# A change to a kernel

A Trainium2 kernel in raw Bass. Each change is traced through the code before it is run; then its result is given, and at the end why.

## The inputs

From the reference program:

~~~python
kernel_name = 'mk_cond_resid_d1_seqx_r4_586c96'
~~~

The reference program's inputs, by name, type and shape:

~~~text
x: float32 [128, 64, 1024]
cond_512: float32 [128, 128]
L0_cond_weights: float32 [4, 64, 64, 3]
L0_cond_biases: float32 [4, 64]
L0_cond_mod_w: float32 [4, 64, 128]
L0_cond_mod_b: float32 [4, 64]
~~~

## The kernel

This version passes the check below. Parts that the changes do not touch are left out, as marked.

~~~python
from contextlib import ExitStack
import concourse.bass as bass
from concourse import mybir
ALU = mybir.AluOpType
ACT = mybir.ActivationFunctionType
F32 = mybir.dt.float32
F32R = mybir.dt.float32r
B = 128
C = 64
NG = 4
NGR = B // NG
NC = NG * C
Q = 2
NQ = B // Q
H = 256
XW = H + 2
EC = 32
XR = 3
XH = 3
TR = 2
YR = 2
NP = 4
NX = 9
JUNK = 12
EPS = 1e-8 * (C * 9)
PROLOGUE = [(0, 0), (0, 1), (0, 2), (0, 3), (0, 4), (0, 5), (0, 6), (1, 0), (1, 1)]
FIRST = [[(1, 2), (1, 3)], [(1, 4), (1, 5), (1, 6)], [(2, 0), (2, 1)], [(2, 2), (2, 3), (3, 0), (3, 1)]]
SLOTS = [[(1, 4), (1, 5), (1, 6)], [(2, 2)], [(2, 3)], [(3, 0), (3, 1)]]
S0, W0, W1, S2, W2, W3, W4 = range(7)
PARTS = [slice(S0, W1 + 1), slice(S2, W3 + 1)]
XO, XE0, XO1 = range(3)
def units_of(b):
    g, i = divmod(b, NG)
    return [(g + d, u) for d, u in (SLOTS if g else FIRST)[i] if g + d < NGR]
ORDER = PROLOGUE + [x for b in range(B) for x in units_of(b)]
PLACE = {x: n for n, x in enumerate(ORDER)}
def build(nc, xin, xe, cw, a2, b1, q3, ed, wt2, wt, m2, m301, eye, out, oute):
    with ExitStack() as ctx:
        def sb(name, shape, dt=F32):
            return ctx.enter_context(nc.sbuf_tensor(name, shape, dt))
        def sem(name):
            return ctx.enter_context(nc.semaphore(name))
        X = sb("X", [128, XR, Q, 4, XW])
        xh = sb("xh", [128, XH, Q, 3, XW], F32R)
        xl = sb("xl", [128, XH, Q, 3, XW], F32R)
        T = sb("T", [128, TR, Q, 2, H])
        Wf = sb("Wf", [128, 2, 7, 128])
        W = sb("W", [128, 2, 7, 2, 2, 2, 128], F32R)
        M = sb("M", [128, 2, 2, 128], F32R)
# ... lines 50 to 56 left out
        ID = sb("ID", [128, 2, 128])
# ... lines 58 to 66 left out
        E = sb("E", [128, 4, 3, 128])
        MS = sb("MS", [128, 2 * 128 + 8])
        EYE = sb("EYE", [128, 128])
        S = sb("S", [128, 4, B])
        DD = sb("DD", [128, 4, B])
        RR = sb("RR", [128, 4, B])
# ... lines 73 to 82 left out
        XE = sb("XE", [128, B, 8])
        EP = sb("EP", [128, B, 3])
        ZE = sb("ZE", [128, EC, 7])
        Y = sb("Y", [128, EC, 12])
        U = sb("U", [128, EC, 10])
        HH = sb("HH", [128, EC, 10])
# ... lines 89 to 93 left out
        WT = Tw[0:64, 0:768].rearrange("p (l t m) -> p l t m", l=4, t=3)
        A2f = Tw[:, 768:1280]
        Cf = Tw[:, 1280:1792].rearrange("p (d m) -> p d m", d=4)
        SQ = X[0:64, XR - 1].rearrange("p q e k -> p (q e k)")[:, 0:1536].rearrange("p (l t m) -> p l t m", l=4, t=3)
        M301 = flat3(Wf, 0, 384)
        eyes = [EYE[:]] + [flat3(Wf, a, a + 128) for a in (384, 512, 640)]
        ST = MS[:, 128:256]
        BB = MS[:, 256:264].rearrange("p (k l) -> p k l", k=2)
        b1w = flat(b1s, 0, 4 * C).rearrange("p (s c) -> p s c", s=4)
        B1hw, B1lw = (t[:].rearrange("p a v b -> p (a v b)") for t in (B1h, B1l))
        XS = flat(b1s, 0, 8 * EC).rearrange("p (b n) -> p b n", n=8)
        XB = flat(b1s, 8 * EC, 15 * EC).rearrange("p (b n) -> p b n", n=7)
        Y2 = flat(RR, 0, 10 * EC).rearrange("p (b n) -> p b n", n=10)
        def psum(name):
            return ctx.enter_context(nc.psum_tensor(name, [128, 512], F32))
        pg = [psum(f"pg{i}") for i in range(NP)]
        pe_ = psum("pe")
        py = [psum(f"py{i}") for i in range(YR)]
        ps = psum("ps")
        pm = ps[:, 0:H]
        RP = pe_[:, 128:512].rearrange("p (l b) -> p l b", l=3)
        kp = pe_[0:64, 128:256]
        scales = {2: pg[3][:, 0:128], 3: pg[2][:, 0:128], 0: ps[:, 0:128], 1: ps[:, 128:256]}
        s_in = {n: sem("i_" + n) for n in ("m2", "m301", "wt2", "wt", "q3", "a2", "cw", "b1", "ed", "xe", "eye")}
        s_x = [sem(f"x{i}") for i in range(XR)]
        s_st = [sem(f"st{i}") for i in range(TR)]
        s_w = [sem("w0"), sem("w1")]
        s_w0, s_w1 = sem("w00"), sem("w01")
        s_h0, s_l0, s_sa = sem("h0"), sem("l0"), sem("sa")
        s_xh, s_xl = sem("xh"), sem("xl")
        s_s, s_cd = sem("s"), sem("cd")
        s_a, s_ae, s_p, s_y, s_eo = (sem(n) for n in ("a", "ae", "p", "y", "eo"))
        s_c, s_ce = sem("c"), sem("ce")
        s_q3f, s_q3h, s_q3l = sem("q3f"), sem("q3h"), sem("q3l")
        s_q2h, s_q2l, s_gh, s_gl, s_wh, s_wl = (sem(n) for n in ("q2h", "q2l", "gh", "gl", "wh", "wl"))
        s_id = sem("id")
        s_e, s_ed = sem("e"), sem("ed")
        s_a2, s_cl, s_b1d = sem("a2l"), sem("cl"), sem("b1d")
        s_pp, s_ch, s_eps, s_ms, s_sq, s_ss, s_rr, s_sc, s_k0, s_b1, s_j, s_ey, s_vh, s_vl, s_k = (
            sem(n) for n in ("pp", "ch", "eps", "ms", "sq", "ss", "rr", "sc", "k0", "b1", "j", "ey", "vh", "vl", "k"))
        PP_S2, PP_E2, PP_S3, PP_S01, PP_B1, PP_E, PP_K1, PP_K2, PP_K3 = range(1, 10)
        SC_S3, SC_D32, SC_D21, SC_D, SC_K2, SC_K3, SC_CV = range(1, 8)
        K_A2, K_B1, K_C, K_K1 = 1, 2, 3, 4
        AT = {2: 0, 0: 1, 1: 2, 3: 3}
        L = {0: 0, 1: 1, 3: 2, 2: 3}
        r32 = lambda ap: ap.bitcast(F32)
        def bc(ap, n):
            return ap.unsqueeze(2).to_broadcast([ap.shape[0], ap.shape[1], n])
        def bc2(ap, n):
            return ap.rearrange("p (a b) -> p a b", a=2).unsqueeze(2).to_broadcast([ap.shape[0], 2, n * C, 2])
        def split_mm(eng, o, wh_, wl_, rh, rl, first, last, onto=False):
            eng.matmul(o, wh_, rh, start=first, stop=False, skip_group_check=onto)
            eng.matmul(o, wh_, rl, start=False, stop=False, skip_group_check=onto)
            return eng.matmul(o, wl_, rh, start=False, stop=last, skip_group_check=onto)
        def lone_mm(eng, o, wh_, wl_, r, first, last):
            eng.matmul(o, wh_, r, start=first, stop=False)
            return eng.matmul(o, wl_, r, start=False, stop=last)
        def lone_low(eng, h, f):
            return eng.tensor_tensor(h, f, r32(h), ALU.subtract)
        gs = lambda ap, g: ap[:, g * NG:(g + 1) * NG]
        bank = lambda ap, v: ap[:, 0:256 * v].rearrange("p (a v m) -> p a v m", a=2, v=v)
        cols = lambda ap: ap.rearrange("p a (m b) -> p a m b", b=2) if len(ap.shape) == 3 else ap.rearrange(
            "p a v (m b) -> p a (v m) b", b=2)
        cnt = lambda g, u: PLACE[g, u] + 1
        q3b = lambda: q3s[:].rearrange("p v o -> p (v o)").unsqueeze(2).to_broadcast([128, 2 * C, 2])
        q3d = lambda g, a: D32[:, g * NG + 2 * a:g * NG + 2 * a + 2].unsqueeze(1).to_broadcast([128, 2 * C, 2])
        taps_of = lambda g, t, k: W[:, g % 2, PARTS[k], t, :, 0].rearrange("p v a m -> p a v m")
        lo, hi = slice(0, 64), slice(64, 128)
        crossed = lambda g: 16 * (NX * (g // 2 + 1) - (3 if g == NGR - 1 else 0))
        block = ctx.enter_context(nc.Block())
        @block.sync
        def _(sp):
            for n, dst, src in (("m2", MS[:], m2),
                                ("m301", M301, m301),
                                ("q3", q3s[:], q3.rearrange("p (k o) -> p k o", k=2)),
                                ("b1", b1w, b1.rearrange("p (s c) -> p s c", s=4)),
                                ("a2", A2f, a2)):
                sp.dma_start(dst, src).then_inc(s_in[n], 16)
            def load(n):
                if n == XR - 1:
                    sp.wait_ge(s_pp, PP_E)
                if n >= XR:
                    sp.wait_ge(s_xl, n - XR + 1)
                sp.dma_start(X[:, n % XR, :, 0:2], xin[n * Q:(n + 1) * Q].rearrange("b p e k -> p b e k")
                             ).then_inc(s_x[n % XR], 16)
            def store(n):
                sp.wait_ge(s_y, Q * (n + 1))
                sp.dma_start(out[n * Q:(n + 1) * Q].rearrange("b p e k -> p b e k"), T[:, n % TR]
                             ).then_inc(s_st[n % TR], 16)
            def cross(g, k):
                w = r32(W[:, g % 2])
                sp.wait_ge(s_wh, 3 * g + k + 1)
                sp.wait_ge(s_wl, 3 * g + k + 1)
                a = slice(0 if g else 1, 2)
                if k == 0:
                    sp.dma_start(w[hi, S0:W1 + 1, :, a, 1], w[lo, S0:W1 + 1, :, a, 0]).then_inc(s_w[g % 2], 16)
                    sp.dma_start(w[lo, S0, :, a, 1], w[hi, W0, :, a, 0]).then_inc(s_w[g % 2], 16)
                    sp.dma_start(w[lo, W1, :, a, 1], w[hi, W0, :, a, 0]).then_inc(s_w[g % 2], 16)
                elif k == 1:
                    sp.dma_start(w[hi, S2:W3 + 1, :, a, 1], w[lo, S2:W3 + 1, :, a, 0]).then_inc(s_w[g % 2], 16)
                    sp.dma_start(w[lo, W2, :, a, 1], w[hi, W1, :, a, 0]).then_inc(s_w[g % 2], 16)
                    sp.dma_start(w[lo, W3:W4 + 1, :, a, 1], w[hi, W2:W3 + 1, :, a, 0]).then_inc(s_w[g % 2], 16)
                else:
                    sp.dma_start(w[lo, W4, :, a, 0], r32(M[lo, :, a])).then_inc(s_w[g % 2], 16)
                    sp.dma_start(w[hi, W4, :, a, 1], r32(M[lo, :, a])).then_inc(s_w[g % 2], 16)
                    sp.dma_start(w[lo, S2, :, a, 1], r32(M[hi, :, a])).then_inc(s_w[g % 2], 16)
            load(0)
            for n, dst, src in (("cw", Cf, cw.rearrange("p (d m) -> p d m", d=4)),
                                ("ed", E[:], ed.rearrange("p (l t m) -> p l t m", l=4, t=3))):
                sp.dma_start(dst, src).then_inc(s_in[n], 16)
            sp.wait_ge(s_k0, K_B1)
            for p in (lo, hi):
                sp.dma_start(r32(B1dh[p, :]), r32(B1hw[lo, 2 * C:11 * C])).then_inc(s_b1d, 16)
            sp.wait_ge(s_b1, 1)
            for p in (lo, hi):
                sp.dma_start(r32(B1dl[p, :]), r32(B1lw[lo, 2 * C:11 * C])).then_inc(s_b1d, 16)
            load(1)
            load(2)
            sp.dma_start(XE[:], xe).then_inc(s_in["xe"], 16)
            w = r32(W[:, 0])
            sp.wait_ge(s_h0, 1)
            sp.wait_ge(s_l0, 1)
            sp.dma_start(w[hi, S0:W1 + 1, :, 0, 1], w[lo, S0:W1 + 1, :, 0, 0]).then_inc(s_w0, 16)
            sp.dma_start(w[lo, S0, :, 0, 1], w[hi, W0, :, 0, 0]).then_inc(s_w0, 16)
            sp.dma_start(w[lo, W1, :, 0, 1], w[hi, W0, :, 0, 0]).then_inc(s_w1, 16)
            for k in range(3):
                cross(0, k)
# ... lines 221 to 243 left out
            for i in range(TR):
                sp.wait_ge(s_st[i], 16 * (len(range(i, NQ, TR)) + (Q - 1 if i == n % TR else 0)))
            sp.wait_ge(s_eo, 16)
        @block.tensor
        def _(pe):
            def taps(b, o, e, js, onto=False):
                g, i = divmod(b, NG)
                n, q = divmod(b, Q)
                for k, (j, start, stop) in enumerate(js):
                    w = [W[:, g % 2, j, t, i // 2].rearrange("p r (o b) -> p (r o) b", b=2)[:, :, i % 2]
                         for t in range(2)]
                    m = split_mm(pe, o, w[0], w[1], xh[:, n % XH, q, e, k:k + H], xl[:, n % XH, q, e, k:k + H], start, stop, onto)
                return m
            def conv_shared(b):
                g, i = divmod(b, NG)
                n, q = divmod(b, Q)
                if b == 0:
                    pe.wait_ge(s_h0, 2)
                    pe.wait_ge(s_l0, 2)
                    pe.wait_ge(s_w0, 16 * 2)
                    pe.wait_ge(s_vh, 2)
                    pe.wait_ge(s_vl, 2)
                elif i == 0 or b == Q:
                    pe.wait_ge(s_wh, 3 * g + 2)
                    pe.wait_ge(s_wl, 3 * g + 2)
                    pe.wait_ge(s_w[g % 2], crossed(g))
                if b == B - NG:
                    pe.wait_ge(s_vh, 3)
                    pe.wait_ge(s_vl, 3)
                if q == 0:
                    pe.wait_ge(s_xh, n + 1)
                    pe.wait_ge(s_xl, n + 1)
                if b:
                    pe.wait_ge(s_ae, b)
                taps(b, pm, XO, ((S0, True, False), (S2, False, False), (W4, False, True))).then_inc(s_a, 1)
            def conv_rest(b):
                pe.wait_ge(s_ae, b + 1)
                if b == 0:
                    pe.wait_ge(s_w1, 16)
                o = py[b % YR]
                taps(b, o[:, H:2 * H], XO1, ((W1, False, False), (W3, False, True)), True)
                taps(b, o[:, 0:H], XE0, ((W0, False, False), (W2, False, False), (W4, False, True)), True).then_inc(s_p, 1)
            def unit(g, u):
                n = PLACE[g, u]
                o = [bank(pg[n % NP], 1)[:, :, 0]] if u in (1, 6) else [bank(pg[n % NP], 2)[:, :, v] for v in range(2)]
                if n >= NP:
# ... lines 290 to 294 left out
                    else:
                        pe.wait_ge(s_ce, n - NP + 1)
                def a_(p, d):
                    return [t[:, 256 * p + 128 * d:256 * p + 128 * d + 128] for t in (A2h, A2l)]
                def b_(o, v, p, first, last):
                    if p < 2:
                        w = [t[:, 2 * v - p + 1].rearrange("p r i -> p (r i)") for t in (B1h, B1l)]
                        return split_mm(pe, o, *w, Q2h[:, :, p], Q2l[:, :, p], first, last)
                    w = [t[:, (0, 4 * C, 7 * C)[v - 1]:(2 * C, 6 * C, 9 * C)[v - 1]] for t in (B1dh, B1dl)]
                    return lone_mm(pe, o, *w, Q2h[:, :, 2], first, last)
                def c_(o, v, p, first, last):
                    d = v - p
                    if p < 3:
                        return split_mm(pe, o, Ch[:, d, :], Cl[:, d, :], Gh[:, :, p], Gl[:, :, p], first, last)
                    return lone_mm(pe, o, Ch[:, 2 + d, :], Cl[:, 2 + d, :], Gh[:, :, 3], first, last)
# ... lines 310 to 344 left out
                elif u == 5:
# ... lines 346 to 350 left out
                    m = c_(o[1], 3, 3, False, True)
                else:
                    m = c_(o[0], 4, 3, True, True)
                m.then_inc(s_c, 1)
            def edge(c, k):
                pe.wait_ge(s_ed, 5 * c + k + 1)
# ... lines 357 to 363 left out
                elif k == 2:
                    for t in range(3):
                        m = pe.matmul(pe_[:, 0:8 * EC], E[:, 2, t, :], U[:, :, t:t + 8], start=t == 0, stop=t == 2)
                else:
                    for t in range(3):
                        m = pe.matmul(pe_[:, 0:3 * EC], E[:, 3, t, :], XB[:, :, t:t + 5:2], start=t == 0, stop=t == 2)
# ... lines 370 to 373 left out
            def scale(l, w):
                return pe.matmul(scales[l], w, ST, start=True, stop=True)
            def energy(o, l):
                for t in range(3):
                    m = pe.matmul(o, SQ[:, AT[l], t], tmp[0:64, L[l], :], start=t == 0, stop=t == 2)
                return m
            pe.wait_ge(s_in["m2"], 16)
            scale(2, MS[:, 0:128]).then_inc(s_pp, 1)
# ... lines 382 to 399 left out
            for l in (0, 1, 3):
                m = energy(py[1][:, L[l] * 128:L[l] * 128 + 128], l)
            m.then_inc(s_pp, 1)
            pe.wait_ge(s_b1, 1)
            for x in PROLOGUE[2:4]:
                unit(*x)
            def constant(w, l):
                for t in range(3):
                    m = pe.matmul(pe_[0:64, 0:128], w(t), tmp[0:64, l, :], start=t == 0, stop=t == 2)
                m.then_inc(s_pp, 1)
            pe.wait_ge(s_in["ed"], 16)
            pe.wait_ge(s_k0, K_K1)
            constant(lambda t: E[0:64, 1, t, 0:64], 0)
            pe.wait_ge(s_cl, 1)
            for x in PROLOGUE[4:7]:
                unit(*x)
            for x in PROLOGUE[7:]:
                unit(*x)
            for i in range(JUNK):
                pe.matmul(py[i % YR][:, :], A2h[:, 0:128], A2h[:, :], start=True, stop=True)
            conv_shared(0)
            pe.wait_ge(s_sc, SC_K2)
            constant(lambda t: WT[:, AT[2], t], 3)
            conv_shared(1)
            for x in FIRST[0]:
                unit(*x)
            pe.wait_ge(s_sc, SC_K3)
            constant(lambda t: WT[:, AT[3], t], 2)
            conv_rest(0)
            for x in FIRST[1]:
                unit(*x)
            conv_rest(1)
            conv_shared(2)
            for x in FIRST[2]:
                unit(*x)
            conv_rest(2)
            conv_shared(3)
            for x in FIRST[3]:
                unit(*x)
            edge(0, 0)
            for b in range(NG, B):
                g, i = divmod(b, NG)
                for x in units_of(b):
                    unit(*x)
                late = b + 1 < B and units_of(b + 1)
                if not late:
                    conv_shared(b)
                conv_rest(b - 1)
                if late:
# ... lines 449 to 453 left out
        def _(act):
# ... lines 455 to 457 left out
            def x_high(n):
                act.wait_ge(s_x[n % XR], 16 * (n // XR + 1))
                act.wait_ge(s_s, n + 1)
                if n >= XH:
                    act.wait_ge(s_p, Q * (n - XH + 1))
                act.copy(xh[:, n % XH], X[:, n % XR, :, 1:4]).then_inc(s_xh, 1)
            def shared_copy(b):
                act.wait_ge(s_a, b + 1)
                if b >= YR:
                    act.wait_ge(s_y, b - YR + 1)
                act.copy(py[b % YR][:, :].rearrange("p (e k) -> p e k", e=2),
                         pm.unsqueeze(1).to_broadcast([128, 2, H])).then_inc(s_ae, 1)
            def result(b):
                n, q = divmod(b, Q)
                act.wait_ge(s_p, b + 1)
                if q == 0 and n >= TR:
                    act.wait_ge(s_st[n % TR], 16 * (n // TR))
                act.activation(T[:, n % TR, q].rearrange("p e k -> p (e k)"), py[b % YR][:, :], ACT.Identity,
                               bias=cv[:, b:b + 1], scale=DD[:, L[3], b:b + 1]).then_inc(s_y, 1)
            def q3_full(g):
                act.wait_ge(s_q3h, g)
                act.wait_ge(s_q3l, 2 * g)
                for i in range(NG):
                    m = act.mul(Q3f[:, i // 2].rearrange("p v (o b) -> p v o b", b=2)[:, :, :, i % 2], q3s[:],
                                D32[:, g * NG + i:g * NG + i + 1])
                m.then_inc(s_q3f, 1)
            def q3_high(g):
                act.wait_ge(s_q3f, g + 1)
                if g:
                    act.wait_ge(s_c, cnt(g - 1, 1))
                act.copy(Q3h[:], Q3f[:]).then_inc(s_q3h, 1)
            def high(g, u):
                act.wait_ge(s_ce, cnt(g, u))
                k = 1 if u == 1 else 2
                src = bank(pg[PLACE[g, u] % NP], k)
                if u < 2:
                    if g:
                        act.wait_ge(s_c, cnt(g - 1, 3))
                    act.copy(Q2h[:, :, 2 * u:2 * u + k], src).then_inc(s_q2h, 1)
                else:
                    if g:
                        act.wait_ge(s_c, cnt(g - 1, 6))
                    act.copy(Gh[:, :, 2 * u - 4:2 * u - 2], src).then_inc(s_gh, 1)
            def w_high(g, k):
                if k < 2:
                    act.wait_ge(s_cd, 2 * g + k + 1)
                    if g >= 2:
                        act.wait_ge(s_p, NG * (g - 1))
                    act.copy(taps_of(g, 0, k), Wf[:, :, PARTS[k]]).then_inc(s_wh, 1)
                else:
                    act.wait_ge(s_ce, cnt(g, 6))
                    if g:
                        act.wait_ge(s_w[(g - 1) % 2], crossed(g - 1))
                    act.copy(M[:, 0], Wf[:, :, W4]).then_inc(s_wh, 1)
            def pair_high(a, k):
                s_ = (s_wh if a else s_h0)
                if k < 2:
                    act.wait_ge(s_cd, k + 1)
                    act.copy(W[:, 0, PARTS[k], 0, a, 0], Wf[:, a, PARTS[k]]).then_inc(s_, 1)
                else:
                    act.wait_ge(s_ce, cnt(0, 6))
                    act.copy(M[:, 0, a], Wf[:, a, W4]).then_inc(s_, 1)
            def square(a, e):
                return act.activation(SQ[:, a:e].rearrange("p l t (d m) -> p (l t) d m", d=2),
                                      WT[:, a:e].rearrange("p l t m -> p (l t) m").unsqueeze(2).to_broadcast(
                                          [64, 3 * (e - a), 2, C]), ACT.Square).then_inc(s_sq, 1)
            def root(r, e):
                return act.activation(r, e, ACT.Abs_reciprocal_sqrt, bias=eps[:, 0:1]).then_inc(s_rr, 1)
            act.wait_ge(s_eps, 1)
            act.activation(RR[:, 0, 0:1], eps[:], ACT.Abs_reciprocal_sqrt)
            act.wait_ge(s_in["wt2"], 16)
            square(0, 1)
            act.wait_ge(s_in["m2"], 16)
            act.wait_ge(s_pp, PP_S2)
            act.activation(tmp[0:64, L[2]], scales[2][0:64], ACT.Square, bias=BB[0:64, 1, 2:3]).then_inc(s_ss, 1)
            act.wait_ge(s_in["wt"], 16)
            square(1, 4)
            act.wait_ge(s_pp, PP_E2)
            root(RR[:, L[2]], pe_[:, 0:128])
            act.wait_ge(s_in["a2"], 16)
            act.copy(A2h[:], A2f).then_inc(s_k0, 1)
            act.wait_ge(s_in["q3"], 16)
            act.wait_ge(s_sc, SC_D32)
            for i in range(NG):
                m = act.mul(Q3h[:, i // 2].rearrange("p v (o b) -> p v o b", b=2)[:, :, :, i % 2], q3s[:], D32[:, i:i + 1])
            m.then_inc(s_q3h, 1)
            act.wait_ge(s_pp, PP_S01)
            for l in (2, 1):
                act.activation(S[:, l], scales[l], ACT.Identity, bias=BB[:, 1, l:l + 1]).then_inc(s_sa, 1)
            act.activation(tmp[0:64, L[3]], S[0:64, 3], ACT.Square)
            for l in (0, 1):
# ... lines 549 to 552 left out
            act.copy(B1hw[:, C:11 * C].rearrange("p (m h c) -> p m h c", m=5, h=2),
                     py[0][:, 0:5 * C].rearrange("p (m c) -> p m c", m=5).unsqueeze(2).to_broadcast([128, 5, 2, C])).then_inc(s_k0, 1)
            act.wait_ge(s_in["cw"], 16)
            act.copy(Ch[:], Cf).then_inc(s_k0, 1)
            high(0, 0)
            high(0, 1)
            act.wait_ge(s_pp, PP_E)
            root(RR[:, 0:3], py[1][:, 0:384].rearrange("p (l b) -> p l b", l=3))
            act.activation(S[:, 0], scales[0], ACT.Identity, bias=BB[:, 1, 0:1]).then_inc(s_sa, 1)
            x_high(0)
            act.wait_ge(s_k, 1)
            act.mul(tmp[:, 0], DD[:, L[1]], BB[:, 0, 0:1]).then_inc(s_k0, 1)
            high(0, 2)
            q3_high(1)
            high(0, 3)
            pair_high(0, 0)
            act.copy(W[lo, 0, W2, 0, 0, 1], Wf[hi, 0, W1])
            pair_high(0, 1)
            pair_high(0, 2)
            act.copy(W[hi, 0, S2:W3 + 1, 0, 0, 1], Wf[lo, 0, S2:W3 + 1])
            m = act.copy(W[lo, 0, W3:W4 + 1, 0, 0, 1], Wf[hi, 0, W2:W3 + 1])
            m.then_inc(s_vh, 1)
            for p, d, r, q in ((lo, W4, 0, lo), (hi, W4, 1, lo), (lo, S2, 1, hi)):
                m = act.copy(W[p, 0, d, 0, 0, r], Wf[q, 0, W4])
            m.then_inc(s_vh, 1)
            for k in range(3):
                pair_high(1, k)
            high(1, 0)
            shared_copy(0)
            high(1, 1)
            shared_copy(1)
            x_high(1)
            high(1, 2)
            high(1, 3)
            q3_high(2)
            act.wait_ge(s_sc, SC_CV)
            result(0)
            w_high(1, 0)
            result(1)
            shared_copy(2)
            w_high(1, 1)
            w_high(1, 2)
            high(2, 0)
            high(2, 1)
            q3_full(3)
            q3_high(3)
            shared_copy(3)
            x_high(2)
            high(2, 2)
            high(2, 3)
            high(3, 0)
            high(3, 1)
            q3_full(4)
            for b in range(NG, B):
                g, i = divmod(b, NG)
# ... lines 608 to 621 left out
                for x in units_of(b):
                    if x[1] == 4:
                        w_high(x[0], 1)
                        w_high(x[0], 2)
                        if last:
                            for p, d, r, q in ((lo, W4, 0, lo), (hi, W4, 1, lo), (lo, S2, 1, hi)):
                                m = act.copy(W[p, (g + 1) % 2, d, 0, :, r], Wf[q, :, W4])
                            m.then_inc(s_vh, 1)
                if i == 1 and g + 3 < NGR:
# ... lines 631 to 636 left out
        def _(pool):
# ... lines 638 to 642 left out
            for d in range(2):
                pool.memset(r32(W[lo, d, W0, :, :, 1]), 0.0)
            for r in range(XR - 1):
                pool.memset(X[:, r, :, 3, XW - 1:XW], 0.0)
            pool.wait_ge(s_in["eye"], 16)
            for k, e in ((6.0, 1), (15.0, 2), (20.0, 3)):
                m = pool.tensor_scalar(eyes[e], EYE[:], k, None, ALU.mult)
            m.then_inc(s_ey, 1)
            for t in (ZE, Y, U, HH):
                m = pool.memset(t[:], 0.0)
            m.then_inc(s_ms, 1)
            pool.wait_ge(s_ms, 2)
            def q3_full(g):
                if g:
                    pool.wait_ge(s_q3h, g)
                    pool.wait_ge(s_q3l, 2 * g)
                for a in range(2):
                    m = pool.tensor_tensor(Q3f[:, a].rearrange("p v (o b) -> p (v o) b", b=2), q3b(), q3d(g, a), ALU.mult)
                m.then_inc(s_q3f, 1)
            def q3_low(g):
                pool.wait_ge(s_q3h, g + 1)
                pool.tensor_tensor(Q3l[:], Q3f[:, :, 0], r32(Q3h[:, :, 0]), ALU.subtract).then_inc(s_q3l, 1)
                pool.wait_ge(s_q3l, 2 * g + 1)
                lone_low(pool, Q3h[hi, :, 1], Q3f[hi, :, 1]).then_inc(s_q3l, 1)
                pool.wait_ge(s_q3l, 2 * g + 2)
            def identity(g):
                if g:
                    pool.wait_ge(s_ce, cnt(g - 1, 5))
                pool.tensor_tensor(cols(ID[:]), EYE[:, 0:C].unsqueeze(1).unsqueeze(3).to_broadcast([128, 2, C, 2]),
                                   bc2(gs(inv3, g), 1), ALU.mult).then_inc(s_id, 1)
            def columns(n):
                pool.wait_ge(s_x[n % XR], 16 * (n // XR + 1))
                if n == XR - 1:
                    pool.memset(X[:, n, :, 3, XW - 1:XW], 0.0)
                x = X[:, n % XR]
                pool.tensor_tensor(x[:, :, 3, 0:XW - 1], x[:, :, 0, 1:XW], x[:, :, 1, 0:XW - 1], ALU.subtract)
                pool.tensor_tensor(x[:, :, 2], x[:, :, 0], x[:, :, 1], ALU.subtract).then_inc(s_s, 1)
            def x_low(n):
                pool.wait_ge(s_xh, n + 1)
                pool.tensor_tensor(xl[:, n % XH], X[:, n % XR, :, 1:4], r32(xh[:, n % XH]), ALU.subtract).then_inc(s_xl, 1)
            pool.wait_ge(s_sc, SC_D21)
            columns(0)
            pool.wait_ge(s_k0, K_C)
            pool.tensor_tensor(Cl[:], Cf, r32(Ch[:]), ALU.subtract).then_inc(s_cl, 1)
            q3_full(1)
            pool.wait_ge(s_k, 1)
            x_low(0)
            pool.wait_ge(s_sc, SC_D)
            identity(0)
            q3_low(1)
            pool.wait_ge(s_vl, 2)
            pool.wait_ge(s_c, cnt(1, 1))
            columns(1)
            q3_full(2)
# ... lines 697 to 709 left out
        def _(dve):
            chain = [0]
            def link(ins):
                chain[0] += 1
                ins.then_inc(s_ch, 1)
                dve.wait_ge(s_ch, chain[0])
            def reached(ins):
                ins.then_inc(s_sc, 1)
            tt = dve.tensor_tensor
            bias = lambda l: BB[:, 0, l:l + 1]
            def x_low(n):
                dve.wait_ge(s_xh, n + 1)
                tt(xl[:, n % XH], X[:, n % XR, :, 1:4], r32(xh[:, n % XH]), ALU.subtract).then_inc(s_xl, 1)
            def full(g, u):
                n = PLACE[g, u]
                dve.wait_ge(s_c, n + 1)
                k = 1 if u in (1, 6) else 2
                src = cols(bank(pg[n % NP], k))
                if u < 2:
                    m = tt(src, src, bc2(gs(D21, g), k), ALU.mult)
                elif u < 4:
                    m = tt(src, src, bc2(gs(D10c, g), k), ALU.mult)
                elif u < 6:
                    if g:
                        dve.wait_ge(s_wh, 3 * g)
                        dve.wait_ge(s_wl, 3 * g)
                    v = slice(W0, W1 + 1) if u == 4 else slice(W2, W3 + 1)
                    m = tt(cols(Wf[:, :, v]), src, bc2(gs(S[:, 0], g), k), ALU.mult)
                    if u == 5:
                        link(m)
                        if g < 2:
                            return
                        dve.wait_ge(s_id, g + 1)
                        m = tt(Wf[lo, :, W2], Wf[lo, :, W2], ID[lo], ALU.add)
                else:
                    dve.wait_ge(s_cd, 2 * g + 2)
                    m = tt(cols(Wf[lo, :, W4:W4 + 1]), cols(bank(pg[n % NP], 1)[lo]), bc2(gs(S[lo, 0], g), k), ALU.mult)
                m.then_inc(s_ce, 1)
            def low(g, u):
                k = 1 if u == 1 else 2
                src = bank(pg[PLACE[g, u] % NP], k)
                if u == 0:
                    dve.wait_ge(s_q2h, 2 * g + 1)
                    tt(Q2l[:], src, r32(Q2h[:, :, 0:2]), ALU.subtract).then_inc(s_q2l, 1)
                elif u == 1:
                    dve.wait_ge(s_q2h, 2 * g + 2)
                    lone_low(dve, Q2h[hi, :, 2], src[hi, :, 0]).then_inc(s_q2l, 1)
                elif u == 2:
                    dve.wait_ge(s_gh, 2 * g + 1)
                    tt(Gl[:, :, 0:2], src, r32(Gh[:, :, 0:2]), ALU.subtract).then_inc(s_gl, 1)
                else:
                    dve.wait_ge(s_gh, 2 * g + 2)
                    tt(Gl[:, :, 2], src[:, :, 0], r32(Gh[:, :, 2]), ALU.subtract).then_inc(s_gl, 1)
                    lone_low(dve, Gh[hi, :, 3], src[hi, :, 1]).then_inc(s_gl, 1)
            def w_sum(g, k):
                if k == 0:
                    dve.wait_ge(s_ce, cnt(g, 4))
                    tt(Wf[:, :, S0], Wf[:, :, W0], Wf[:, :, W1], ALU.add).then_inc(s_cd, 1)
                else:
                    dve.wait_ge(s_ce, cnt(g, 5))
                    tt(Wf[:, :, S2], Wf[:, :, W2], Wf[:, :, W3], ALU.add)
                    tt(Wf[hi, :, W4], Wf[hi, :, W1], Wf[hi, :, W2], ALU.add).then_inc(s_cd, 1)
            def w_low(g, k):
                dve.wait_ge(s_wh, 3 * g + k + 1)
                if k < 2:
                    m = tt(taps_of(g, 1, k), Wf[:, :, PARTS[k]], r32(taps_of(g, 0, k)), ALU.subtract)
                else:
                    m = tt(M[:, 1], Wf[:, :, W4], r32(M[:, 0]), ALU.subtract)
                m.then_inc(s_wl, 1)
            def edge_in(c):
                cs = slice(c * EC, (c + 1) * EC)
                tt(XS, XE[:, cs, :], bc(S[:, 0, cs], 8), ALU.mult).then_inc(s_ed, 1)
            def edge(c, k, half):
                cs = slice(c * EC, (c + 1) * EC)
                got = lambda a, n: pe_[:, a * EC:(a + n) * EC].rearrange("p (b n) -> p b n", n=n)
                if half == 0:
                    dve.wait_ge(s_e, 4 * c + k + 1)
                    if k == 0:
                        link(tt(Y1[:, :, 0:6], got(0, 6), bc(b0z[:, cs], 6), ALU.add))
                    elif k == 1:
                        v = Y1[:, :, 0:11]
                        tt(v[:, :, 0:11:2], got(0, 6), bc(S[:, 1, cs], 6), ALU.mult)
                        link(tt(v[:, :, 1:10:2], got(6, 5), bc(S[:, 1, cs], 5), ALU.mult))
                        link(dve.tensor_scalar(Y[:, :, 1:12], v, BB[:, 0, 1:2], None, ALU.add))
                    elif k == 2:
                        v = Y1[:, :, 0:8]
                        link(tt(v, got(0, 8), bc(DD[:, L[2], cs], 8), ALU.mult))
                        link(dve.tensor_scalar(HH[:, :, 2:10], v, BB[:, 0, 2:3], None, ALU.add))
                    else:
                        link(tt(Y1[:, :, 0:3], got(0, 3), bc(DD[:, L[3], cs], 3), ALU.mult))
                elif k == 0:
                    tt(ZE[:, :, 1:7], Y1[:, :, 0:6], bc(D10[:, cs], 6), ALU.mult).then_inc(s_ed, 1)
                elif k == 1:
                    link(tt(Y1[:, :, 0:11], Y[:, :, 1:12], Y[:, :, 0:11], ALU.add))
                    link(tt(Y2[:, :, 0:10], Y1[:, :, 1:11], Y1[:, :, 0:10], ALU.add))
                    link(tt(Y1[:, :, 0:9], Y2[:, :, 1:10], Y2[:, :, 0:9], ALU.add))
                    dve.scalar_tensor_tensor(out=U[:, :, 1:10], in0=Y1[:, :, 0:9], scalar=0.25, in1=bc(S[:, 2, cs], 9),
                                             op0=ALU.mult, op1=ALU.mult).then_inc(s_ed, 1)
                elif k == 2:
                    link(tt(Y1[:, :, 0:9], HH[:, :, 1:10], HH[:, :, 0:9], ALU.add))
                    link(tt(Y2[:, :, 0:8], Y1[:, :, 1:9], Y1[:, :, 0:8], ALU.add))
                    link(tt(Y1[:, :, 0:7], Y2[:, :, 1:8], Y2[:, :, 0:7], ALU.add))
                    dve.scalar_tensor_tensor(out=XB, in0=Y1[:, :, 0:7], scalar=0.125, in1=bc(S[:, 3, cs], 7),
                                             op0=ALU.mult, op1=ALU.mult).then_inc(s_ed, 1)
                else:
                    dve.scalar_tensor_tensor(out=EP[:, cs], in0=Y1[:, :, 0:3], scalar=BB[:, 0, 3:4], in1=XE[:, cs, 1:4],
                                             op0=ALU.add, op1=ALU.add).then_inc(s_ed, 1)
                    if c + 1 < B // EC:
                        edge_in(c + 1)
            def newton(l, e, t):
                link(dve.scalar_tensor_tensor(out=t, in0=e, scalar=EPS, in1=RR[:, l], op0=ALU.add, op1=ALU.mult))
                link(dve.scalar_tensor_tensor(out=t, in0=t, scalar=-0.5, in1=RR[:, l], op0=ALU.mult, op1=ALU.mult))
                return dve.scalar_tensor_tensor(out=DD[:, l], in0=t, scalar=1.5, in1=RR[:, l], op0=ALU.add, op1=ALU.mult)
            def pair_low(a, k):
                dve.wait_ge(s_wh if a else s_h0, k + 1)
                if k < 2:
                    m = tt(W[:, 0, PARTS[k], 1, a, 0], Wf[:, a, PARTS[k]], r32(W[:, 0, PARTS[k], 0, a, 0]), ALU.subtract)
                else:
                    m = tt(M[:, 1, a], Wf[:, a, W4], r32(M[:, 0, a]), ALU.subtract)
                m.then_inc(s_wl if a else s_l0, 1)
            def pair_lows(k):
                if k == 1:
                    for p, d, q, e in ((hi, slice(S2, W3 + 1), lo, slice(S2, W3 + 1)), (lo, slice(W2, W2 + 1), hi, slice(W1, W1 + 1)),
                                       (lo, slice(W3, W4 + 1), hi, slice(W2, W3 + 1))):
                        m = tt(W[p, 0, d, 1, 0, 1], Wf[q, 0, e], r32(W[q, 0, e, 0, 0, 0]), ALU.subtract)
                else:
                    dve.wait_ge(s_h0, 3)
                    for p, d, r, q in ((lo, W4, 0, lo), (hi, W4, 1, lo), (lo, S2, 1, hi)):
                        m = tt(W[p, 0, d, 1, 0, r], Wf[q, 0, W4], r32(M[q, 0, 0]), ALU.subtract)
                m.then_inc(s_vl, 1)
            def units_full(g):
                full(g, 4)
                w_sum(g, 0)
                full(g, 5)
                w_low(g, 0)
                dve.wait_ge(s_id, g + 1)
                tt(Wf[lo, :, W2], Wf[lo, :, W2], ID[lo], ALU.add).then_inc(s_ce, 1)
                w_sum(g, 1)
                full(g, 6)
                w_low(g, 1)
            dve.memset(r32(A2h[:]), 0.0).then_inc(s_j, 1)
            for d in range(2):
                dve.memset(r32(W[hi, d, W4, :, :, 0]), 0.0)
            stt = dve.scalar_tensor_tensor
            two = lambda ap: ap.rearrange("p (l b) -> p l b", l=2)
            dve.wait_ge(s_in["m2"], 16)
            dve.wait_ge(s_rr, 1)
            link(newton(L[2], pe_[:, 0:128], tmp[:, L[2]]))
            dve.wait_ge(s_pp, PP_S3)
            reached(dve.tensor_scalar(S[:, 3], scales[3], BB[:, 1, 3:4], None, ALU.add))
            dve.wait_ge(s_sc, SC_S3)
            reached(tt(D32[:], DD[:, L[2]], S[:, 3], ALU.mult))
# ... lines 862 to 870 left out
            tt(Q3l[:], Q3f[:, :, 0], r32(Q3h[:, :, 0]), ALU.subtract).then_inc(s_q3l, 1)
            lone_low(dve, Q3h[hi, :, 1], Q3f[hi, :, 1]).then_inc(s_q3l, 1)
            dve.wait_ge(s_sa, 2)
            reached(tt(D21[:], S[:, 1], S[:, 2], ALU.mult))
            dve.wait_ge(s_sc, SC_D21)
            full(0, 0)
            full(0, 1)
            dve.wait_ge(s_k0, K_B1)
            dve.wait_ge(s_ms, 1)
            tt(B1lw[:, C:11 * C].rearrange("p (m h c) -> p m h c", m=5, h=2),
               py[0][:, 0:5 * C].rearrange("p (m c) -> p m c", m=5).unsqueeze(2).to_broadcast([128, 5, 2, C]),
               r32(B1hw[:, C:11 * C]).rearrange("p (m h c) -> p m h c", m=5, h=2), ALU.subtract).then_inc(s_b1, 1)
            low(0, 0)
            low(0, 1)
            dve.wait_ge(s_rr, 2)
            link(newton(slice(0, 3), py[1][:, 0:384].rearrange("p (l b) -> p l b", l=3), RP))
            stt(out=D10c[:], in0=DD[:, L[0]], scalar=1.0 / 32.0, in1=DD[:, L[1]], op0=ALU.mult, op1=ALU.mult).then_inc(s_k, 1)
            dve.wait_ge(s_k, 1)
            full(0, 2)
            reached(stt(out=inv3[:], in0=py[1][:, 256:384], scalar=EPS, in1=DD[:, L[3]], op0=ALU.add, op1=ALU.mult))
            stt(out=b0z[:], in0=py[1][:, 0:128], scalar=EPS, in1=DD[:, L[0]], op0=ALU.add, op1=ALU.mult)
            full(0, 3)
            low(0, 2)
            low(0, 3)
            dve.wait_ge(s_sa, 3)
            full(0, 4)
            w_sum(0, 0)
            full(0, 5)
            pair_low(0, 0)
            dve.wait_ge(s_id, 1)
            tt(Wf[lo, :, W2], Wf[lo, :, W2], ID[lo], ALU.add).then_inc(s_ce, 1)
            w_sum(0, 1)
            full(0, 6)
            pair_low(0, 1)
            pair_lows(1)
            pair_lows(2)
            full(1, 0)
            dve.wait_ge(s_pp, PP_K1)
            link(stt(out=kp, in0=pe_[0:64, 0:128], scalar=0.5, in1=D21[lo], op0=ALU.mult, op1=ALU.mult))
            reached(stt(out=tmp[lo, 3], in0=S[lo, 2], scalar=BB[lo, 0, 1:2], in1=kp, op0=ALU.mult, op1=ALU.add))
            full(1, 1)
            pair_low(1, 0)
            low(1, 0)
            low(1, 1)
            dve.wait_ge(s_pp, PP_K2)
            link(stt(out=kt[lo], in0=pe_[0:64, 0:128], scalar=2.0, in1=DD[lo, L[2], :], op0=ALU.mult, op1=ALU.mult))
            link(dve.tensor_scalar(kt[lo], kt[lo], BB[lo, 0, 2:3], None, ALU.add))
            reached(tt(tmp[lo, 2], kt[lo], S[lo, 3, :], ALU.mult))
            pair_low(1, 1)
            pair_low(1, 2)
            full(1, 2)
            full(1, 3)
            low(1, 2)
            low(1, 3)
            dve.wait_ge(s_pp, PP_K3)
            link(tt(cv[lo], pe_[0:64, 0:128], DD[lo, L[3], :], ALU.mult))
            link(dve.tensor_scalar(cv[lo], cv[lo], BB[lo, 0, 3:4], None, ALU.add))
            reached(dve.tensor_copy(cv[hi], cv[lo]))
            units_full(1)
            w_low(1, 2)
            full(2, 0)
            full(2, 1)
            low(2, 0)
            low(2, 1)
            tt(D10[:], DD[:, L[0]], DD[:, L[1]], ALU.mult)
            dve.tensor_scalar(b0z[:], b0z[:], bias(0), None, ALU.mult)
            dve.wait_ge(s_in["xe"], 16)
            dve.wait_ge(s_ms, 2)
            edge_in(0)
            full(2, 2)
            dve.wait_ge(s_xl, 2)
            x_low(2)
            full(2, 3)
            low(2, 2)
            low(2, 3)
            full(3, 0)
            full(3, 1)
            low(3, 0)
            low(3, 1)
            for b in range(NG, B):
# ... lines 951 to 958 left out
                for x in us:
                    full(*x)
                    if x[1] in (4, 5):
                        w_sum(x[0], x[1] - 4)
                if not first and b % Q == 1 and n < NQ:
                    x_low(n)
# ... lines 965 to 969 left out
                elif i == 1 and g + 1 < NGR:
                    w_low(g + 1, 2)
                    if g + 2 == NGR:
                        for p, d, r, q in ((lo, W4, 0, lo), (hi, W4, 1, lo), (lo, S2, 1, hi)):
                            m = tt(W[p, (g + 1) % 2, d, 1, :, r], Wf[q, :, W4], r32(M[q, 0]), ALU.subtract)
                        m.then_inc(s_vl, 1)
                if i == 2:
# ... lines 977 to 980 left out
def layouts(x, cond_512, w, bia, mw, mb):
    import numpy as np
    f = np.float32
    B, C, L = x.shape
# ... lines 985 to 1022 left out
_ORDER = ["xin", "xe", "cw", "a2", "b1", "q3", "ed", "wt2", "wt", "m2", "m301", "eye"]
def kernel(x, cond_512, L0_cond_weights, L0_cond_biases, L0_cond_mod_w, L0_cond_mod_b):
# ... lines 1025 to 1031 left out
    args = [nc.dram_tensor(f"in_{n}", d[n].shape, F32, kind="ExternalInput").ap() for n in _ORDER]
    out = nc.dram_tensor("out_0", (B, 128, 2, H), F32, kind="ExternalOutput").ap()
    oute = nc.dram_tensor("out_1", (128, B, 3), F32, kind="ExternalOutput").ap()
# ... lines 1035 to 1042 left out
~~~

## The check

Each version is built for the chip and then run in the instruction-level simulator with its race detector on. The run must end, and the outputs must be finite and agree with the reference within bounds. A version can fail by a data race, a semaphore race, a deadlock, NaN or inf, wrong values, a read of memory that it has not written, or a refusal by the build. The simulator fills memory that was never written with NaN and refuses most reads of bytes that still belong to an earlier tile.

## Change 1, to the kernel above

~~~diff
--- before.py
+++ after.py
@@ -119,7 +119,7 @@
         s_st = [sem(f"st{i}") for i in range(TR)]
         s_w = [sem("w0"), sem("w1")]
         s_w0, s_w1 = sem("w00"), sem("w01")
-        s_h0, s_l0, s_sa = sem("h0"), sem("l0"), sem("sa")
+        s_h0, s_l0, s_sa, s_c0, s_c1 = (sem(n) for n in ("h0", "l0", "sa", "c0", "c1"))
         s_xh, s_xl = sem("xh"), sem("xl")
         s_s, s_cd = sem("s"), sem("cd")
         s_a, s_ae, s_p, s_y, s_eo = (sem(n) for n in ("a", "ae", "p", "y", "eo"))
@@ -421,6 +421,8 @@
             pe.wait_ge(s_sc, SC_K2)
             constant(lambda t: WT[:, AT[2], t], 3)
             conv_shared(1)
+            pe.wait_ge(s_cd, 2)
+            pe.wait_ge(s_c1, 1)
             for x in FIRST[0]:
                 unit(*x)
             pe.wait_ge(s_sc, SC_K3)
@@ -512,10 +514,13 @@
             def pair_high(a, k):
                 s_ = (s_wh if a else s_h0)
                 if k < 2:
-                    act.wait_ge(s_cd, k + 1)
+                    act.wait_ge(s_cd if a else s_c0, k + 1)
                     act.copy(W[:, 0, PARTS[k], 0, a, 0], Wf[:, a, PARTS[k]]).then_inc(s_, 1)
                 else:
-                    act.wait_ge(s_ce, cnt(0, 6))
+                    if a:
+                        act.wait_ge(s_c1, 1)
+                    else:
+                        act.wait_ge(s_ce, cnt(0, 6))
                     act.copy(M[:, 0, a], Wf[:, a, W4]).then_inc(s_, 1)
             def square(a, e):
                 return act.activation(SQ[:, a:e].rearrange("p l t (d m) -> p (l t) d m", d=2),
@@ -575,11 +580,12 @@
             for p, d, r, q in ((lo, W4, 0, lo), (hi, W4, 1, lo), (lo, S2, 1, hi)):
                 m = act.copy(W[p, 0, d, 0, 0, r], Wf[q, 0, W4])
             m.then_inc(s_vh, 1)
-            for k in range(3):
-                pair_high(1, k)
             high(1, 0)
             shared_copy(0)
+            pair_high(1, 0)
             high(1, 1)
+            pair_high(1, 1)
+            pair_high(1, 2)
             shared_copy(1)
             x_high(1)
             high(1, 2)
@@ -820,6 +826,23 @@
                 link(dve.scalar_tensor_tensor(out=t, in0=e, scalar=EPS, in1=RR[:, l], op0=ALU.add, op1=ALU.mult))
                 link(dve.scalar_tensor_tensor(out=t, in0=t, scalar=-0.5, in1=RR[:, l], op0=ALU.mult, op1=ALU.mult))
                 return dve.scalar_tensor_tensor(out=DD[:, l], in0=t, scalar=1.5, in1=RR[:, l], op0=ALU.add, op1=ALU.mult)
+            def pair_full(a, u):
+                n = PLACE[0, u]
+                dve.wait_ge(s_c, n + 1)
+                sc = S[:, 0, 2 * a:2 * a + 2]
+                if u == 5:
+                    src = pg[n % NP][:, :].rearrange("p (a v m b) -> p a (v m) b", a=2, v=2, b=2)[:, a]
+                    return link(tt(Wf[:, a, W2:W3 + 1].rearrange("p v (m b) -> p (v m) b", b=2), src,
+                                   sc.unsqueeze(1).to_broadcast([128, 2 * C, 2]), ALU.mult))
+                src = pg[n % NP][lo, 0:256].rearrange("p (a m b) -> p a m b", a=2, b=2)[:, a]
+                return tt(Wf[lo, a, W4].rearrange("p (m b) -> p m b", b=2), src, sc[lo].unsqueeze(1).to_broadcast([64, C, 2]), ALU.mult)
+            def pair_sums(a):
+                m = tt(Wf[lo, a, W2], Wf[lo, a, W2], ID[lo, a], ALU.add)
+                link(m)
+                if a == 0:
+                    dve.sem_inc(s_ce, 1)
+                tt(Wf[:, a, S2], Wf[:, a, W2], Wf[:, a, W3], ALU.add)
+                return tt(Wf[hi, a, W4], Wf[hi, a, W1], Wf[hi, a, W2], ALU.add)
             def pair_low(a, k):
                 dve.wait_ge(s_wh if a else s_h0, k + 1)
                 if k < 2:
@@ -894,13 +917,13 @@
             low(0, 3)
             dve.wait_ge(s_sa, 3)
             full(0, 4)
-            w_sum(0, 0)
-            full(0, 5)
+            dve.wait_ge(s_ce, cnt(0, 4))
+            tt(Wf[:, 0, S0], Wf[:, 0, W0], Wf[:, 0, W1], ALU.add).then_inc(s_c0, 1)
+            pair_full(0, 5)
             pair_low(0, 0)
             dve.wait_ge(s_id, 1)
-            tt(Wf[lo, :, W2], Wf[lo, :, W2], ID[lo], ALU.add).then_inc(s_ce, 1)
-            w_sum(0, 1)
-            full(0, 6)
+            pair_sums(0).then_inc(s_c0, 1)
+            pair_full(0, 6).then_inc(s_ce, 1)
             pair_low(0, 1)
             pair_lows(1)
             pair_lows(2)
@@ -909,6 +932,10 @@
             link(stt(out=kp, in0=pe_[0:64, 0:128], scalar=0.5, in1=D21[lo], op0=ALU.mult, op1=ALU.mult))
             reached(stt(out=tmp[lo, 3], in0=S[lo, 2], scalar=BB[lo, 0, 1:2], in1=kp, op0=ALU.mult, op1=ALU.add))
             full(1, 1)
+            tt(Wf[:, 1, S0], Wf[:, 1, W0], Wf[:, 1, W1], ALU.add).then_inc(s_cd, 1)
+            pair_full(1, 5)
+            pair_sums(1).then_inc(s_cd, 1)
+            pair_full(1, 6).then_inc(s_c1, 1)
             pair_low(1, 0)
             low(1, 0)
             low(1, 1)
~~~

### Trace

1. Hunks in order.
- Two semaphores, `s_c0` and `s_c1`, are added.
- PE gains `wait_ge(s_cd, 2)` and `wait_ge(s_c1, 1)` before `FIRST[0]`, that is units (1,2) and (1,3).
- `pair_high` waits on `s_c0` for a=0, and on `s_cd`/`s_c1` for a=1.
- On ACT, the three `pair_high(1, k)` calls move behind `high(1, 0)` and `shared_copy(0)`, and those for k=1 and k=2 also behind `high(1, 1)`.
- DVE gains `pair_full` and `pair_sums`, which touch `Wf`, `ID`, `S` and banks `pg[1]`, `pg[2]`.
- DVE's group 0 sequence now handles a=0 first. The a=1 half follows `full(1, 1)`.

2. Shapes. For u=5, `pg[1][:, :]` as `(a v m b)` with a=v=b=2 gives m=64, so `[:, a]` is [128,128,2]. The output `Wf[:, a, W2:W3+1]` regroups to [128,128,2], and `sc` broadcasts to [128,128,2]. For u=6, 256 columns give [64,64,2] on each side. Batch 2a+b takes `S[:, 0, 2a+b]`, as `bc2` arranged it. Each operation has one PSUM input at most. These are legal.

3. Does the count on `s_ce` still name the right unit? `PLACE` gives (0,4)=4, (0,5)=5, (0,6)=6, (1,0)=7, (1,1)=8, (1,2)=9, (1,3)=10. `full(0, 4)` brings `s_ce` to 5, and DVE waits for that. `dve.sem_inc(s_ce, 1)` brings 6, and `pair_full(0, 6)` brings 7. `full(1, 0)` and `full(1, 1)` bring 8 and 9. `sem_inc` is not an engine instruction, and the Trainium skill's PSUM page warns that a sequencer increment may fire before earlier work completes. Here `link(m)` comes just before it and waits on `s_ch`, which m raises at completion, so the a=0 add has landed. The count holds.

4. Does PE overwrite `pg[1]` or `pg[2]` too early? (1,2) is n=9, bank 1; (1,3) is n=10, bank 2. The usual `s_ce` waits of 6 and 7 now cover only the a=0 reads. `pair_full(1, 5)` is linked, and `pair_full(1, 6).then_inc(s_c1, 1)` follows it. PE's new `pe.wait_ge(s_c1, 1)` therefore closes both banks. (1,0) and (1,1) use banks 3 and 0, which are unaffected.

5. Do ACT's reads of `Wf` see finished data? `pair_high(0, 0)` needs S0, W0, W1: `full(0, 4)` is waited for, and the S0 sum raises `s_c0` to 1. `pair_high(0, 1)` waits for 2, raised by the last operation of `pair_sums(0)`; the S2 sum before it is on DVE's FIFO queue. `pair_high(0, 2)` waits for `s_ce` 7, the low half of W4, the high half being covered by `s_c0` 2. For a=1 the values are `s_cd` 1, `s_cd` 2 and `s_c1` 1, with the same meaning. W[..., a=1] is not read by `conv_shared(0)` or `conv_shared(1)`, since i//2 is 0 for both. These reads close.

6. Same-engine dependencies on DVE. `pair_full(a, 5)` ends in `link`, and so does the `ID` add; the S2 and W4 sums then read settled data. `pair_low(0, 1)` waits for `s_h0` 2, which follows `s_c0` 2. `pair_low(1, k)` waits for `s_wh`, which follows `s_cd` or `s_c1`. No stale read appears.

7. Is there a wait cycle? ACT's `high(1, 0)` needs `s_ce` 8, after `full(1, 0)`. `shared_copy(0)` needs `conv_shared(0)`, whose needs, besides `s_xh` and `s_xl` at 1, are `s_h0`, `s_l0`, `s_vh`, `s_vl` at 2 and the crossings; all of these come from a=0 work. DVE then needs PP_K1, which PE posts before `conv_shared(0)`, and unit (1,1), which is in the prologue. It runs through `s_c1` without needing ACT's a=1 copies. PE's K2 constant needs SC_K2, reached before `full(1, 1)`. `conv_shared(1)` needs `s_ae` 1. PE's new waits are then met. `pair_low(1, 0)` needs `s_wh` 1 from ACT, already free to run. No cycle shows.

8. Later counts. `s_cd` still ends group 0 at 2, so `w_high(1, 0)` waiting for 3 and `full(1, 6)` waiting for 4 are unchanged. `full(1, 4)` waits for `s_wh` and `s_wl` at 3, which guards the a=1 half of `Wf`; ACT's a=0 copies precede those on its queue. This closes.

9. Who else relied on the old meaning of `s_ce` 6? GpSimd's `identity(g)` has `pool.wait_ge(s_ce, cnt(g - 1, 5))` and then writes all of `ID`. For g=1 that is `s_ce` 6. Formerly the increment sat on `tt(Wf[lo, :, W2], Wf[lo, :, W2], ID[lo], ALU.add)`, which read both halves of `ID`. Now 6 is raised after `ID[lo, 0]` alone is read. `ID[lo, 1]` is read by `pair_sums(1)`, after `full(1, 0)`, PP_K1, `full(1, 1)` and `pair_full(1, 5)`. The guard no longer covers that read.

10. Does something else on the GpSimd queue hold `identity(1)` back? Printed before it are `s_vl` 2, `s_c` at `cnt(1, 1)`=9, `columns(1)` and `q3_full(2)`. `s_vl` 2 is raised before `full(1, 0)`. `s_c` 9 is PE finishing (1,1), which DVE consumes before `pair_sums(1)`. `q3_full(2)` waits for `s_q3h` 2 and `s_q3l` 4, both from group 1's early work. None follows the `ID[lo, 1]` read.

11. Could an unprinted call order it? An `x_low(1)` on GpSimd would wait for `s_xh` 2, from `x_high(1)`, which now follows `pair_high(1, 2)` and its wait for `s_c1`. If that stood before `identity(1)`, the read would be ordered. The lines after `q3_full(2)` are left out, so the position is not known. The only ordering printed for the overwrite is the `s_ce` wait, and it falls short.

12. Weighing. Shapes, counts, PE bank reuse, ACT reads and progress all close. The fault is the early release of `ID`: `identity(1)` on GpSimd may write it while DVE has still to read `ID[lo, 1]` for batches 2 and 3. The race detector would meet that as unordered accesses before wrong values are compared. The left-out GpSimd lines could still order the two, so the forecast is a data race with real doubt.

Verdict before the run: it fails with a data race (chance of passing: 42 in 100).

### Result

The version failed with a data race.

~~~text
RaceCondition: Single-core race (core 0)
READ(ID) without proper synchronization with prior op WRITE(ID) which is Pool instruction #35, but this READ is only synchronized with Pool instructions through #30.
Prior Instruction I-8757 :  PL TensorTensor wait:S[ce]>=6 out=[dt.float32@ID_set:[[256, 128], [1, 256]]] in=[dt.float32@EYE_set:[[128, 128], [0, 2], [1, 64], [0, 2]], dt.float32@inv3_set+4:[[128, 128], [2, 2], [0, 64], [1, 2]]] op=AluOpType.mult  update:S[id]++1
Current Instruction I-9257 : DVE TensorTensor wait:S[ch]>=10 out=[dt.float32@Wf_set+1408:[[1792, 64], [1, 128]]] in=[dt.float32@Wf_set+1408:[[1792, 64], [1, 128]], dt.float32@ID_set+128:[[256, 64], [1, 128]]] op=AluOpType.add  update:S[ch]++1
~~~

## Trying a fix

Step 9 already found this fault. Pool instruction #35, waiting for `S[ce]>=6`, is `identity(1)` writing `ID`. The DVE add reading `ID_set+128` is `pair_sums(1)` reading `ID[lo, 1]`; it knows Pool only through #30. `identity(1)` must wait for that add, whose completion `s_cd` 2 already implies.

~~~diff
--- before.py
+++ after.py
@@ -675,4 +675,6 @@
                 if g:
                     pool.wait_ge(s_ce, cnt(g - 1, 5))
+                if g == 1:
+                    pool.wait_ge(s_cd, 2)
                 pool.tensor_tensor(cols(ID[:]), EYE[:, 0:C].unsqueeze(1).unsqueeze(3).to_broadcast([128, 2, C, 2]),
                                    bc2(gs(inv3, g), 1), ALU.mult).then_inc(s_id, 1)
~~~

The second `ID` add is linked through `s_ch` before the sum that raises `s_cd` to 2, so the overwrite comes after both halves are read. Later groups read `ID` whole before their `s_ce` increment. DVE reaches this sum without needing `s_id` 2, and the later `s_cd` increments follow on DVE, so neither a cycle nor a changed count appears. A second race hidden by the first, perhaps in left-out lines, is the main risk. Chance of passing: 86 in 100.

The patched version passed the check.

The pass confirms that the wait for `s_cd` 2 cures this race and that no cycle or second fault stops the check; the patched version was not run on a chip. The wait also covers the two sums behind the second `ID` add, slightly more than needed. It gives up a start of `identity(1)` before the second half's work, and whatever follows on the GpSimd queue waits too. Releasing `ID` by halves would be another mend.

## Why change 1 failed

The rule comes from the code: a buffer's release must follow its last read. In the passing kernel the sixth `s_ce` increment sat on the add that read both halves of `ID[lo]`, so the wait in `identity(g)` protected both. A chip could be harmed, because batches 2 and 3 could receive group 1's identity terms.

The trace in hindsight. Step 9 decided it, and step 10 holds: no printed wait covers the second half. The recount agrees: `cnt(0, 5)` is 6, `cnt(1, 1)` is 9, and banks 1 and 2 belong to units 5 and 6.

Step 11 left open an ordering through `x_low(1)`, which rested on left-out GpSimd lines. The result settles that: the write came before the read in the simulated run, so no such ordering held it back, and the patched version adds an explicit wait. The trace named no second fault, and the pass shows none.

To carry over. When one operation that carried a release count is split into halves, list every wait on that count, on every engine, and check that each buffer it frees has had its last read in both halves.
